# Timing of the softplus and dt jobs on ScalarE and GpSimd inside the layer 1 scan loop

A Trainium2 kernel in raw Bass, reviewed for correctness before it was run.

## The reference

~~~python
import numpy as np
import jax
import jax.numpy as jnp
def _softmax(x, axis=-1):
    return jax.nn.softmax(x, axis=axis)
def _gelu(x):
    return jax.nn.gelu(x, approximate=True)
def _silu(x):
    return jax.nn.silu(x)
def _sigmoid(x):
    return jax.nn.sigmoid(x)
def _layernorm(x, axis=-1, eps=1e-05):
    m = jnp.mean(x, axis=axis, keepdims=True)
    v = jnp.var(x, axis=axis, keepdims=True)
    return (x - m) / jnp.sqrt(v + eps)
def _scatter_add(tgt, idx, src, axis=0):
    return tgt.at[idx].add(src)
def _segment_sum(src, seg, n):
    return jax.ops.segment_sum(src, seg, n)
kernel_name = 'mk_cond_seq_d2_seqx_r2_06de17'
def setup_inputs(seed: int=0):
    np.random.seed(seed)
    _w = jnp.asarray
    def _rec_inputs():
        import jax
        import jax.numpy as jnp
        _rk = jax.random.key(seed)
        x = 7.22e-05 + 1 * jax.random.normal(jax.random.fold_in(_rk, 1), (8, 512, 512), jnp.float32)
        _lenS = 512 - jax.random.randint(jax.random.fold_in(_rk, 7), (8,), 0, max(1, 512 // 4) + 1, jnp.int32)
        _lenS2 = 512 - jax.random.randint(jax.random.fold_in(_rk, 8), (8,), 0, max(1, 512 // 4) + 1, jnp.int32)
        cond_2048 = 0.00782532 + 1.00527 * jax.random.normal(jax.random.fold_in(_rk, 11), (8, 1024), jnp.float32)
        _validS = jnp.arange(512)[None, :] < _lenS[:, None]
        _validS2 = jnp.arange(512)[None, :] < _lenS2[:, None]
        _causal = jnp.tril(jnp.ones((512, 512), dtype=bool))
        mask_BxSx1_fk1 = jnp.where(jnp.ones((8, 512, 1), dtype=bool), 1.0, 0.0).astype(jnp.float32)
        return (x, cond_2048, mask_BxSx1_fk1)
    x, cond_2048, mask_BxSx1_fk1 = _rec_inputs()
    def _L0_cond_setup():
        import jax, jax.numpy as jnp
        import numpy as np
        B, T, D, H, TE = (4, 1024, 512, 8, 1024)
        EPS = 1e-05
        def _ln(x, w, b):
            m = jnp.mean(x, axis=-1, keepdims=True)
            v = jnp.mean((x - m) ** 2, axis=-1, keepdims=True)
            return (x - m) * jax.lax.rsqrt(v + EPS) * w + b
        key = jax.random.key(seed)
        ks = jax.random.split(key, 16)
        s = 0.02
        inp = {'x': jax.random.normal(ks[0], (B, T, D), jnp.float32), 'emb': jax.random.normal(ks[1], (B, TE), jnp.float32), 'src_mask': (jax.random.uniform(ks[2], (B, T, 1)) > 0.2).astype(jnp.float32), 'num_head': H, 'ln_w': jnp.ones((D,), jnp.float32), 'ln_b': jnp.zeros((D,), jnp.float32), 'Wq': jax.random.normal(ks[3], (D, D), jnp.float32) * s, 'bq': jnp.zeros((D,), jnp.float32), 'Wk': jax.random.normal(ks[4], (D, D), jnp.float32) * s, 'bk': jnp.zeros((D,), jnp.float32), 'Wv': jax.random.normal(ks[5], (D, D), jnp.float32) * s, 'bv': jnp.zeros((D,), jnp.float32), 'W_emb': jax.random.normal(ks[6], (TE, 2 * D), jnp.float32) * s, 'b_emb': jnp.zeros((2 * D,), jnp.float32), 'ln2_w': jnp.ones((D,), jnp.float32), 'ln2_b': jnp.zeros((D,), jnp.float32), 'W_out': jax.random.normal(ks[7], (D, D), jnp.float32) * s, 'b_out': jnp.zeros((D,), jnp.float32)}
        return inp
    _L0_cond_all = _L0_cond_setup()
    _L0_cond_in = {k: v for k, v in _L0_cond_all.items() if k in ('ln_w', 'ln_b', 'Wq', 'bq', 'Wk', 'bk', 'Wv', 'bv', 'W_emb', 'b_emb', 'ln2_w', 'ln2_b', 'W_out', 'b_out')}
    del _L0_cond_all
    def _L1_cond_setup():
        import jax, jax.numpy as jnp
        import numpy as np
        D = 512
        DI = 1024
        N = 16
        DT_RANK = 64
        D_CONV = 4
        EPS = 1e-05
        def _layernorm(x, g, b):
            mu = jnp.mean(x, axis=-1, keepdims=True)
            var = jnp.mean((x - mu) ** 2, axis=-1, keepdims=True)
            return (x - mu) * jax.lax.rsqrt(var + EPS) * g + b
        def _mamba(xn, in_proj_w, conv_w, conv_b, x_proj_w, dt_proj_w, dt_proj_b, A_log, D_param, out_proj_w):
            b, sl, _ = xn.shape
            xz = jnp.einsum('bsd,ed->bse', xn, in_proj_w)
            x_in, z = jnp.split(xz, 2, axis=-1)
            xt = jnp.transpose(x_in, (0, 2, 1))
            u = jax.lax.conv_general_dilated(xt, conv_w[:, None, :], (1,), [(D_CONV - 1, 0)], feature_group_count=DI, dimension_numbers=('NCH', 'OIH', 'NCH')) + conv_b[None, :, None]
            u = jax.nn.silu(jnp.transpose(u, (0, 2, 1)))
            x_dbl = jnp.einsum('bsd,ed->bse', u, x_proj_w)
            dt_r, B, C = jnp.split(x_dbl, [DT_RANK, DT_RANK + N], axis=-1)
            dt = jax.nn.softplus(jnp.einsum('bsr,dr->bsd', dt_r, dt_proj_w) + dt_proj_b)
            A = -jnp.exp(A_log)
            def step(h, inp):
                dt_t, B_t, C_t, u_t = inp
                dA = jnp.exp(dt_t[:, :, None] * A)
                h = h * dA + (dt_t * u_t)[:, :, None] * B_t[:, None, :]
                y = jnp.einsum('bdn,bn->bd', h, C_t)
                return (h, y)
            seq = (jnp.transpose(dt, (1, 0, 2)), jnp.transpose(B, (1, 0, 2)), jnp.transpose(C, (1, 0, 2)), jnp.transpose(u, (1, 0, 2)))
            h0 = jnp.zeros((b, DI, N), xn.dtype)
            _, ys = jax.lax.scan(step, h0, seq)
            y = jnp.transpose(ys, (1, 0, 2)) + u * D_param
            y = y * jax.nn.silu(z)
            return jnp.einsum('bsd,ed->bse', y, out_proj_w)
        key = jax.random.key(seed)
        ks = jax.random.split(key, 16)
        s = lambda fan: 1.0 / np.sqrt(fan)
        inp = {'x': jax.random.normal(ks[0], (2, 1024, D), jnp.float32), 'c': jax.random.normal(ks[1], (2, 2 * D), jnp.float32), 'ln_g': jnp.ones((D,), jnp.float32), 'ln_b': jnp.zeros((D,), jnp.float32), 'ada_w': jax.random.normal(ks[2], (3 * D, 2 * D), jnp.float32) * s(2 * D), 'ada_b': jnp.zeros((3 * D,), jnp.float32), 'in_proj_w': jax.random.normal(ks[3], (2 * DI, D), jnp.float32) * s(D), 'conv_w': jax.random.normal(ks[4], (DI, D_CONV), jnp.float32) * s(D_CONV), 'conv_b': jnp.zeros((DI,), jnp.float32), 'x_proj_w': jax.random.normal(ks[5], (DT_RANK + 2 * N, DI), jnp.float32) * s(DI), 'dt_proj_w': jax.random.normal(ks[6], (DI, DT_RANK), jnp.float32) * s(DT_RANK), 'dt_proj_b': jax.random.uniform(ks[7], (DI,), jnp.float32, -4.0, -2.0), 'A_log': jnp.tile(jnp.log(jnp.arange(1, N + 1, dtype=jnp.float32)), (DI, 1)), 'D_param': jnp.ones((DI,), jnp.float32), 'out_proj_w': jax.random.normal(ks[8], (D, DI), jnp.float32) * s(DI)}
        return inp
    _L1_cond_all = _L1_cond_setup()
    _L1_cond_in = {k: v for k, v in _L1_cond_all.items() if k in ('ln_g', 'ln_b', 'ada_w', 'ada_b', 'in_proj_w', 'conv_w', 'conv_b', 'x_proj_w', 'dt_proj_w', 'dt_proj_b', 'A_log', 'D_param', 'out_proj_w')}
    del _L1_cond_all
    return {'x': x, 'cond_2048': cond_2048, 'mask_BxSx1_fk1': mask_BxSx1_fk1, 'L0_cond_ln_w': _L0_cond_in['ln_w'], 'L0_cond_ln_b': _L0_cond_in['ln_b'], 'L0_cond_Wq': _L0_cond_in['Wq'], 'L0_cond_bq': _L0_cond_in['bq'], 'L0_cond_Wk': _L0_cond_in['Wk'], 'L0_cond_bk': _L0_cond_in['bk'], 'L0_cond_Wv': _L0_cond_in['Wv'], 'L0_cond_bv': _L0_cond_in['bv'], 'L0_cond_W_emb': _L0_cond_in['W_emb'], 'L0_cond_b_emb': _L0_cond_in['b_emb'], 'L0_cond_ln2_w': _L0_cond_in['ln2_w'], 'L0_cond_ln2_b': _L0_cond_in['ln2_b'], 'L0_cond_W_out': _L0_cond_in['W_out'], 'L0_cond_b_out': _L0_cond_in['b_out'], 'L1_cond_ln_g': _L1_cond_in['ln_g'], 'L1_cond_ln_b': _L1_cond_in['ln_b'], 'L1_cond_ada_w': _L1_cond_in['ada_w'], 'L1_cond_ada_b': _L1_cond_in['ada_b'], 'L1_cond_in_proj_w': _L1_cond_in['in_proj_w'], 'L1_cond_conv_w': _L1_cond_in['conv_w'], 'L1_cond_conv_b': _L1_cond_in['conv_b'], 'L1_cond_x_proj_w': _L1_cond_in['x_proj_w'], 'L1_cond_dt_proj_w': _L1_cond_in['dt_proj_w'], 'L1_cond_dt_proj_b': _L1_cond_in['dt_proj_b'], 'L1_cond_A_log': _L1_cond_in['A_log'], 'L1_cond_D_param': _L1_cond_in['D_param'], 'L1_cond_out_proj_w': _L1_cond_in['out_proj_w']}
def reference(x, cond_2048, mask_BxSx1_fk1, L0_cond_ln_w, L0_cond_ln_b, L0_cond_Wq, L0_cond_bq, L0_cond_Wk, L0_cond_bk, L0_cond_Wv, L0_cond_bv, L0_cond_W_emb, L0_cond_b_emb, L0_cond_ln2_w, L0_cond_ln2_b, L0_cond_W_out, L0_cond_b_out, L1_cond_ln_g, L1_cond_ln_b, L1_cond_ada_w, L1_cond_ada_b, L1_cond_in_proj_w, L1_cond_conv_w, L1_cond_conv_b, L1_cond_x_proj_w, L1_cond_dt_proj_w, L1_cond_dt_proj_b, L1_cond_A_log, L1_cond_D_param, L1_cond_out_proj_w):
    import jax
    import jax.numpy as jnp
    def _L0_cond_ref(x, emb, src_mask, num_head, ln_w, ln_b, Wq, bq, Wk, bk, Wv, bv, W_emb, b_emb, ln2_w, ln2_b, W_out, b_out):
        import jax, jax.numpy as jnp
        import numpy as np
        B, T, D, H, TE = (4, 1024, 512, 8, 1024)
        EPS = 1e-05
        def _ln(x, w, b):
            m = jnp.mean(x, axis=-1, keepdims=True)
            v = jnp.mean((x - m) ** 2, axis=-1, keepdims=True)
            return (x - m) * jax.lax.rsqrt(v + EPS) * w + b
        b, t, d = x.shape
        h = num_head
        dh = d // h
        xn = _ln(x, ln_w, ln_b)
        q = xn @ Wq + bq
        k = xn @ Wk + bk + (1.0 - src_mask) * -1000000.0
        q = jax.nn.softmax(q.reshape(b, t, h, dh), axis=-1)
        k = jax.nn.softmax(k.reshape(b, t, h, dh), axis=1)
        v = ((xn @ Wv + bv) * src_mask).reshape(b, t, h, dh)
        att = jnp.einsum('bnhd,bnhl->bhdl', k, v)
        y = jnp.einsum('bnhd,bhdl->bnhl', q, att).reshape(b, t, d)
        emb_out = (jax.nn.silu(emb) @ W_emb + b_emb)[:, None, :]
        scale, shift = jnp.split(emb_out, 2, axis=2)
        hh = _ln(y, ln2_w, ln2_b) * (1.0 + scale) + shift
        hh = jax.nn.silu(hh) @ W_out + b_out
        return x + hh
    def _L1_cond_ref(x, c, ln_g, ln_b, ada_w, ada_b, in_proj_w, conv_w, conv_b, x_proj_w, dt_proj_w, dt_proj_b, A_log, D_param, out_proj_w):
        import jax, jax.numpy as jnp
        import numpy as np
        D = 512
        DI = 1024
        N = 16
        DT_RANK = 64
        D_CONV = 4
        EPS = 1e-05
        def _layernorm(x, g, b):
            mu = jnp.mean(x, axis=-1, keepdims=True)
            var = jnp.mean((x - mu) ** 2, axis=-1, keepdims=True)
            return (x - mu) * jax.lax.rsqrt(var + EPS) * g + b
        def _mamba(xn, in_proj_w, conv_w, conv_b, x_proj_w, dt_proj_w, dt_proj_b, A_log, D_param, out_proj_w):
            b, sl, _ = xn.shape
            xz = jnp.einsum('bsd,ed->bse', xn, in_proj_w)
            x_in, z = jnp.split(xz, 2, axis=-1)
            xt = jnp.transpose(x_in, (0, 2, 1))
            u = jax.lax.conv_general_dilated(xt, conv_w[:, None, :], (1,), [(D_CONV - 1, 0)], feature_group_count=DI, dimension_numbers=('NCH', 'OIH', 'NCH')) + conv_b[None, :, None]
            u = jax.nn.silu(jnp.transpose(u, (0, 2, 1)))
            x_dbl = jnp.einsum('bsd,ed->bse', u, x_proj_w)
            dt_r, B, C = jnp.split(x_dbl, [DT_RANK, DT_RANK + N], axis=-1)
            dt = jax.nn.softplus(jnp.einsum('bsr,dr->bsd', dt_r, dt_proj_w) + dt_proj_b)
            A = -jnp.exp(A_log)
            def step(h, inp):
                dt_t, B_t, C_t, u_t = inp
                dA = jnp.exp(dt_t[:, :, None] * A)
                h = h * dA + (dt_t * u_t)[:, :, None] * B_t[:, None, :]
                y = jnp.einsum('bdn,bn->bd', h, C_t)
                return (h, y)
            seq = (jnp.transpose(dt, (1, 0, 2)), jnp.transpose(B, (1, 0, 2)), jnp.transpose(C, (1, 0, 2)), jnp.transpose(u, (1, 0, 2)))
            h0 = jnp.zeros((b, DI, N), xn.dtype)
            _, ys = jax.lax.scan(step, h0, seq)
            y = jnp.transpose(ys, (1, 0, 2)) + u * D_param
            y = y * jax.nn.silu(z)
            return jnp.einsum('bsd,ed->bse', y, out_proj_w)
        ada = jnp.einsum('bc,ec->be', jax.nn.silu(c), ada_w) + ada_b
        shift, scale, gate = jnp.split(ada, 3, axis=1)
        xn = _layernorm(x, ln_g, ln_b)
        xn = xn * (1.0 + scale[:, None, :]) + shift[:, None, :]
        x_ssm = _mamba(xn, in_proj_w, conv_w, conv_b, x_proj_w, dt_proj_w, dt_proj_b, A_log, D_param, out_proj_w)
        return x + gate[:, None, :] * x_ssm
    x = _L0_cond_ref(x, cond_2048, mask_BxSx1_fk1, 8, L0_cond_ln_w, L0_cond_ln_b, L0_cond_Wq, L0_cond_bq, L0_cond_Wk, L0_cond_bk, L0_cond_Wv, L0_cond_bv, L0_cond_W_emb, L0_cond_b_emb, L0_cond_ln2_w, L0_cond_ln2_b, L0_cond_W_out, L0_cond_b_out)
    x = _L1_cond_ref(x, cond_2048, L1_cond_ln_g, L1_cond_ln_b, L1_cond_ada_w, L1_cond_ada_b, L1_cond_in_proj_w, L1_cond_conv_w, L1_cond_conv_b, L1_cond_x_proj_w, L1_cond_dt_proj_w, L1_cond_dt_proj_b, L1_cond_A_log, L1_cond_D_param, L1_cond_out_proj_w)
    return x
_drawn_inputs = setup_inputs
def setup_inputs(seed=0):
    import zlib
    import numpy as np
    out = dict(_drawn_inputs(seed))
    spreads = {'L0_cond_ln_w': (1.0, 0.6),
     'L0_cond_ln_b': (0.0, 0.1),
     'L0_cond_bq': (0.0, 0.8),
     'L0_cond_bk': (0.0, 0.8),
     'L0_cond_bv': (0.0, 0.1),
     'L0_cond_b_emb': (0.0, 0.1),
     'L0_cond_ln2_w': (1.0, 0.2),
     'L0_cond_ln2_b': (0.0, 0.269),
     'L0_cond_b_out': (0.0, 0.1),
     'L1_cond_ln_g': (1.0, 0.2),
     'L1_cond_ln_b': (0.0, 0.1),
     'L1_cond_ada_b': (0.0, 0.1),
     'L1_cond_conv_b': (0.0, 0.1),
     'L1_cond_D_param': (1.0, 0.2)}
    factors = {'L0_cond_Wq': 8.0, 'L0_cond_Wk': 8.0}
    for name, (base, spread) in spreads.items():
        noise = np.random.default_rng([zlib.crc32(name.encode()), seed]).standard_normal(out[name].shape)
        drawn = base * np.exp(spread * noise) if base else spread * noise
        out[name] = jnp.asarray(drawn.astype(out[name].dtype))
    for name, factor in factors.items():
        out[name] = (out[name] * factor).astype(out[name].dtype)
    return out
~~~

## The kernel before

This version passed the check below.

Parts that the change does not touch are left out, as marked.

~~~python
from contextlib import ExitStack
import concourse.bass as bass
from concourse import mybir
F32 = mybir.dt.float32
ALU = mybir.AluOpType
ACT = mybir.ActivationFunctionType
AX = mybir.AxisListType
P = 128
EPS = 1e-5
MASK_BIAS = 1e6
def build(nc, d):
    B, T, D = d["x"].shape
    TT, DT = T // P, D // P
    H = 8
    DH = D // H
    PAIRS = H // 2
    KC = d["cond"].shape[1]
    DI = d["w_out2"].shape[0]
    CT = DI // P
    N = 16
    R = 64
    XP = R + 2 * N
    NU = 2
    UN = N // NU
    NG = 4
    GN = N // NG
    WR = 4
    UB = CT * UN
# ... lines 29 to 35 left out
    NCOL = at
    assert NCOL == d["cols"].shape[1]
    ctx = ExitStack()
    with ctx:
        def sb(name, n):
            return ctx.enter_context(nc.sbuf_tensor(name, [P, n], F32))
        def sem(name):
            return ctx.enter_context(nc.semaphore(name))
# ... lines 44 to 81 left out
        TD = TT * D
        ARENA = 37888
# ... lines 84 to 114 left out
        bankA = ctx.enter_context(nc.psum_tensor("bankA", [P, 4, 512], F32))
        bankB = ctx.enter_context(nc.psum_tensor("bankB", [P, 4, 512], F32))
# ... lines 117 to 119 left out
        S = {n: sem(n) for n in (
# ... lines 121 to 132 left out
        STEPS = [["D1", "Z1", "O0", "O1a"], ["D2", "O1b", "Z2", "O2"], ["D3", "Z3", "O3", "I0"],
                 ["D4", "Z4", "I1", "I2", "I3"], ["D5", "Z5", "I4", "I5"], ["D6", "Z6", "I6", "I7"],
                 ["D7", "Z7", "P"], ["D8", "Z8"]]
        PRODUCTS = {"D": 1, "Z": DT, "O": CT, "I": DT, "P": CT}
        def has(name, first, last):
            return not (first and name[0] == "O") and not (last and (name[0] in "IP" or name[1:] == str(CT)))
        def batch_jobs(first, last):
            return [n.rstrip("a") for step in STEPS for n in step if n[-1] != "b" and has(n.rstrip("ab"), first, last)]
        def spread(c, first, last):
            seq = []
            for n in STEPS[c]:
                name, kt = n.rstrip("ab"), PRODUCTS[n[0]]
                ks = range(kt // 2) if n[-1] == "a" else range(kt // 2, kt) if n[-1] == "b" else range(kt)
                if has(name, first, last):
                    seq += [(name, k) for k in ks]
            return [[x for n, x in enumerate(seq) if n * UN // len(seq) == k] for k in range(UN)]
        def read_at(late, kinds, first, last):
            out = [[] for _ in range(UB)]
            for c in range(CT):
                for e, part in enumerate(spread(c, first, last)):
                    for name, k in part:
                        if k == PRODUCTS[name[0]] - 1 and name[0] in kinds:
                            out[min(c * UN + e + late, UB - 1)].append(name)
            return out
        DVE_AHEAD, ACT_AHEAD, POOL_AHEAD = 3, 4, 3
        JOBS_A_BATCH = len(batch_jobs(False, False))
        number, n = {}, 0
        pre = [f"I{j}" for j in range(CT)] + ["P", "D0", "Z0"]
        for copy, jobs in (("pre", pre), ("first", batch_jobs(True, False)), ("odd", batch_jobs(False, False)),
                           ("even", batch_jobs(False, False))):
            for j in jobs:
                number[copy, j] = n
                n += 1
        n += (B // 2 - 2) * 2 * JOBS_A_BATCH
        for copy, jobs in (("last", batch_jobs(False, True)), ("post", ["O0", "O1", "O2", "O3"])):
            for j in jobs:
                number[copy, j] = n
# ... lines 170 to 174 left out
        COPIES_LOOP = [("odd", 1), ("even", 2)]
# ... lines 176 to 182 left out
        def l1_iterations(eng, body):
            body("first", 0, 0, 0, True, False)
            with eng.Fori(0, B // 2 - 1) as it:
                for copy, off in COPIES_LOOP:
                    body(copy, it, it * 2 + off, off % 2, False, False)
            body("last", 0, B - 1, (B - 1) % 2, False, True)
        def started(b):
            return not (isinstance(b, int) and b == 0)
        BY_LAST_USE = (1, 2, 3, 0)
# ... lines 192 to 195 left out
        def _(sp_):
# ... lines 197 to 248 left out
            def load_bc(b):
# ... lines 250 to 254 left out
                for g in range(NG):
                    rows = d["bc_d"].rearrange("n t -> (n t)").rearrange("(a m) -> a m", a=1)
                    if started(b):
                        sp_.wait_ge(S["bx_done"], UB * b - UN + 2 * (g + 1))
                        sp_.sem_inc(S["sync_passed"], 1)
                    sp_.dma_start(a_bb[:, g * GN * T:(g + 1) * GN * T], rows[:, g * GN * T:(g + 1) * GN * T].to_broadcast([P, GN * T])).then_inc(b_in[g], 16)
                    if started(b):
                        sp_.wait_ge(S["hc_done"], UB * b - UN + 2 * (g + 1))
                        sp_.sem_inc(S["sync_passed"], 1)
                    sp_.dma_start(a_cb[:, g * GN * T:(g + 1) * GN * T], rows[:, (N + g * GN) * T:(N + (g + 1) * GN) * T].to_broadcast([P, GN * T])).then_inc(c_in[g], 16)
# ... lines 265 to 284 left out
            load_bc(0)
            def l1(copy, it, b, par, first, last):
                if not last:
                    if not first:
                        sp_.wait_ge(S["reduced"], UB * b)
                        sp_.sem_inc(S["sync_passed"], 1)
                    load_xm(b + 1, 1 - par)
                if not first:
                    outputs(b - 1)
                if not last:
                    load_bc(b + 1)
            l1_iterations(sp_, l1)
# ... lines 297 to 300 left out
        def _(pe):
# ... lines 302 to 439 left out
            def whole(copy, b, par, names):
                for name in names:
                    run(copy, 0, b, par, name, range(PRODUCTS[name[0]]))
            def l1(copy, it, b, par, first, last):
                for c in range(CT):
                    parts = spread(c, first, last)
                    for k in range(UN):
                        u = UB * b + c * UN + k
                        pe.wait_ge(S["hc_done"], u + 1)
                        if k == 0 and not (first and c == 0):
                            pe.wait_ge(S["y_raw"], CT * b + c)
                        for n in range(NU):
                            mm = pe.matmul(ybank, ident[:, :], work[:, (c * UN + k) % WR, n, :],
                                           start=(k == 0 and n == 0), stop=(k == UN - 1 and n == NU - 1))
                        mm.then_inc(S["reduced"], 1)
                        for name in dict.fromkeys(n for n, _ in parts[k]):
# ... lines 456 to 462 left out
        def _(act):
# ... lines 464 to 480 left out
                        act.wait_ge(S["xnT_mm"], DT * i + m + 1)
                        act.activation(xnT[:, m, :], bankA[:, m, :], ACT.Identity, scale=cols[:, col["ln_w"] + m:col["ln_w"] + m + 1],
                                       bias=cols[:, col["ln_b"] + m:col["ln_b"] + m + 1]).then_inc(S["xnT_sb"], 1)
                    if not started(i):
                        act.wait_ge(S["cond_in"], 16)
                        act.activation(cond[:, :], cond[:, :], ACT.Silu).then_inc(S["cond_act"], 1)
                    for m in range(DT):
                        act.wait_ge(S["kmax_done"], DT * i + m + 1)
                        act.activation(ekT[:, m, :], ekT[:, m, :], ACT.Exp, bias=nkmax[:, m:m + 1], accum_out=ksum[:, m:m + 1]).then_inc(S["k_exp"], 1)
                if prev and not cur_:
                    conv_starts(range(3))
                if prev:
                    act.wait_ge(S["cur0_set"], 2 * i)
                    for m in range(DT):
                        act.wait_ge(S["yT_mm"], DT * (i - 1) + m + 1)
                        if m == 0 and not second(i):
                            act.wait_ge(S["wo_mm"], TT * (i - 1))
                        act.activation(sT[:, m, :], bankA[:, m, :], ACT.Silu, scale=cur[:, m:m + 1], bias=cur[:, DT + m:DT + m + 1]).then_inc(S["sT_done"], 1)
                if prev and not cur_:
                    for j in range(3):
                        conv_silu(0, 0, j)
                    conv_starts(range(3, CT))
                if cur_:
                    for t in range(TT):
                        act.wait_ge(S["q_shift"], TT * i + t + 1)
                        act.activation(q_sb[:, t, :], q_sb[:, t, :], ACT.Exp).then_inc(S["q_exp"], 1)
                if prev:
                    act.wait_ge(S["ln3_norm"], 4 * i)
                    for t in range(TT):
                        if not second(i):
                            act.wait_ge(S["xhT_mm"], DT * (i - 1))
                        act.activation(xh[:, t, :], xr[:, t, :], ACT.Identity, scale=rstd3[:, t:t + 1], bias=nmr3[:, t:t + 1]).then_inc(S["xh_done"], 1)
                if cur_:
                    for m in range(DT):
                        act.wait_ge(S["eqT_mm"], DT * i + m + 1)
                        act.activation(eqT[:, m, :], bankB[:, m, :], ACT.Identity).then_inc(S["eqT_sb"], 1)
                    if prev:
                        xh_out(i)
                    if nxt:
                        normalise0(i + 1)
                    else:
                        condition(0, 0)
                    act.wait_ge(S["ln2_norm"], 4 * (i + 1))
                    for t in range(TT):
                        act.activation(y_sb[:, t, :], y_sb[:, t, :], ACT.Identity, scale=rstd2[:, t:t + 1], bias=nmr2[:, t:t + 1]).then_inc(S["yn_done"], 1)
                else:
                    xh_out(i)
            def condition(b, par):
                act.wait_ge(S["cur1_set"], 2 * (b + 1))
                act.wait_ge(S["xm_in"], 16 * (b + 1))
                for m in range(DT):
                    act.activation(xmT[par][:, m, :], xmT[par][:, m, :], ACT.Identity, scale=cur[:, 3 * DT + m:3 * DT + m + 1],
                                   bias=cur[:, 4 * DT + m:4 * DT + m + 1]).then_inc(S["xmT_done"], 1)
            def conv_start(copy, it, name, b, npar):
                j = int(name[1])
                bank, before = job(copy, it, name)
                act.wait_ge(filled[bank], before + 1)
                act.activation(uy[npar][:, j, :], gbank[bank], ACT.Identity, scale=cols[:, col["conv_w"] + 4 * j + 3:col["conv_w"] + 4 * j + 4],
                               bias=cols[:, col["conv_b"] + j:col["conv_b"] + j + 1]).then_inc(S["conv_a"], 1)
            def conv_silu(b, npar, j):
                act.wait_ge(S["conv_tap"], 3 * (CT * b + j + 1))
                act.activation(uy[npar][:, j, :], uy[npar][:, j, :], ACT.Silu).then_inc(S["u_done"], 1)
            def evacuate_P(copy, it, b):
                bank, before = job(copy, it, "P")
                act.wait_ge(filled[bank], before + 1)
                if started(b):
                    act.wait_ge(S["bcd_stored"], 16 * b)
                act.activation(xd[0:XP, :], gbank[bank][0:XP, :], ACT.Identity).then_inc(S["xd_done"], 1)
                act.wait_ge(S["xd_done"], b + 1)
                act.sem_inc(freed[bank], 1)
            def softplus(copy, it, name, tile):
                bank, before = job(copy, it, name)
                c = int(name[1]) % CT
                bias = cols[:, col["dt_b"] + c:col["dt_b"] + c + 1]
                act.wait_ge(filled[bank], before + 1)
                if started(tile):
                    act.wait_ge(S["dt_done"], tile)
                    act.wait_ge(S["dtu_done"], tile)
                act.activation(dt[:, c % 2, :], gbank[bank], ACT.Relu, bias=bias)
                act.activation(sp, gbank[bank], ACT.Abs, bias=bias).then_inc(S["sp_step"], 1)
                act.wait_ge(S["sp_step"], 3 * tile + 1)
                act.sem_inc(freed[bank], 1)
                act.activation(sp, sp, ACT.Exp, scale=-1.0).then_inc(S["sp_step"], 1)
                act.wait_ge(S["sp_step"], 3 * tile + 2)
                act.activation(sp, sp, ACT.Ln, bias=1.0).then_inc(S["sp_step"], 1)
            def silu_z(copy, it, name, tile):
                bank, before = job(copy, it, name)
                act.wait_ge(filled[bank], before + 1)
                if not (isinstance(tile, int) and tile < 2):
                    act.wait_ge(S["y_done"], tile - 1)
                act.activation(sz[:, int(name[1]) % 2, :], gbank[bank], ACT.Silu).then_inc(S["sz_done"], 1)
                act.wait_ge(S["sz_done"], tile + 1)
                act.sem_inc(freed[bank], 1)
            def conv_starts(tiles):
                for j in tiles:
                    conv_start("pre", 0, f"I{j}", 0, 0)
            normalise0(0)
            l0_iterations(act, l0)
            for j in range(3, CT):
                conv_silu(0, 0, j)
            evacuate_P("pre", 0, 0)
            act.wait_ge(S["dA_zeroed"], 1)
            softplus("pre", 0, "D0", 0)
            silu_z("pre", 0, "Z0", 0)
            def l1(copy, it, b, par, first, last):
                reads = read_at(ACT_AHEAD, "DIPZ", first, last)
                convs = read_at(DVE_AHEAD, "I", first, last)
                silus_to = 0
                for c in range(CT):
                    tile = CT * b + c
                    for k in range(UN):
                        u = UB * b + c * UN + k
                        if k == 0:
                            act.wait_ge(S["dt_done"], tile + 1)
                        if not (first and c == 0 and k < 2):
                            act.wait_ge(S["scanned"], u - 1)
                        for n in range(NU):
                            s = neg_a[:, c * N + NU * k + n:c * N + NU * k + n + 1]
                            e = act.activation(dA[:, k % 2, n, 1:T], dt[:, c % 2, 1:T], ACT.Exp, scale=s)
                        e.then_inc(S["a_ready"], 1)
                        for name in reads[c * UN + k]:
                            if name[0] == "D":
                                softplus(copy, it, name, CT * b + int(name[1]))
                            elif name[0] == "I":
                                conv_start(copy, it, name, b + 1, 1 - par)
                            elif name[0] == "P":
                                evacuate_P(copy, it, b + 1)
                            else:
                                silu_z(copy, it, name, CT * b + int(name[1]))
                                unit = c * UN + k
                                for conv in convs[silus_to:unit]:
                                    for j in conv:
                                        conv_silu(b + 1, 1 - par, int(j[1]))
                                silus_to = unit
                        if k == 5 and not last and c == 0:
                            condition(b + 1, 1 - par)
            l1_iterations(act, l1)
        @block.vector
        def _(dve):
            def column(name, j):
                return cols[:, col[name] + j:col[name] + j + 1]
            def moments(src, st, m_v, s, before):
                for t in range(TT):
                    e = dve.bn_stats(st[:, 6 * t:6 * t + 6], src[:, t, :])
                e.then_inc(s, 1)
                dve.wait_ge(s, before + 1)
                dve.memset(spare[:, :], 0.0)
                for t in range(TT):
                    e = dve.bn_aggr(m_v[:, 2 * t:2 * t + 2], st[:, 6 * t:6 * t + 6])
                e.then_inc(s, 1)
            dve.memset(a_att, 0.0).then_inc(S["pre_step"], 1)
            dve.wait_ge(S["x_in"], 16)
            moments(xn, stats, mv, S["ln_step"], 0)
            dve.wait_ge(S["nega"], 1)
            dve.tensor_scalar(neg_a[:, :], neg_a[:, :], -1.0, None, ALU.mult).then_inc(S["nega"], 1)
            def columns():
                v = embv[:, :].rearrange("p (m b) -> p m b", m=2 * DT)
                a = adav[:, :].rearrange("p (m b) -> p m b", m=2 * DT)
                def vec(name, n=DT):
                    return cols[:, col[name]:col[name] + n].rearrange("p (m a) -> p m a", a=1).to_broadcast([P, n, B])
                dve.wait_ge(S["emb_mm"], 1)
                dve.tensor_tensor(v, bankA[:, 1, 0:2 * DT * B].rearrange("p (m b) -> p m b", b=B), vec("b_emb", 2 * DT), ALU.add).then_inc(S["emb_col"], 1)
                dve.wait_ge(S["ada_mm"], 1)
                dve.tensor_tensor(a, bankA[:, 2, 0:2 * DT * B].rearrange("p (m b) -> p m b", b=B), vec("b_ada", 2 * DT), ALU.add).then_inc(S["ada_col"], 1)
                dve.wait_ge(S["gate_b_in"], 16)
                dve.tensor_tensor(gate_sb[0:B, :], bankA[0:B, 3, :], gate_b[0:B, :], ALU.add).then_inc(S["gate_row"], 1)
                dve.wait_ge(S["emb_col"], 1)
                dve.wait_ge(S["ada_col"], 1)
                by_batch = lambda x: x[:, :].rearrange("p (b m) -> p m b", b=B)
                for n, (out_scale, out_shift, scale, shift, w, b) in enumerate((
                        (scale0, shift0, v[:, 0:DT, :], v[:, DT:, :], "ln2_w", "ln2_b"),
                        (scale1, shift1, a[:, DT:, :], a[:, 0:DT, :], "g1", "b1"))):
                    dve.tensor_scalar(scale, scale, 1.0, None, ALU.add).then_inc(S["pre_step"], 1)
                    dve.wait_ge(S["pre_step"], 4 * n + 2)
                    dve.tensor_tensor(by_batch(out_scale), scale, vec(w), ALU.mult).then_inc(S["pre_step"], 1)
                    dve.tensor_tensor(by_batch(out_shift), scale, vec(b), ALU.mult).then_inc(S["pre_step"], 1)
                    dve.wait_ge(S["pre_step"], 4 * n + 4)
                    dve.tensor_tensor(by_batch(out_shift), by_batch(out_shift), shift, ALU.add).then_inc(S["pre_step"], 1)
                dve.wait_ge(S["pre_step"], 9)
            def heads(x):
                return x.rearrange("p (h e) -> p h e", h=H)
            def spread(x, n):
                return x.rearrange("p (h a) -> p h a", a=1).to_broadcast([P, H, n])
            def l0(i, prev, cur_, nxt):
                begun = started(i)
                if prev:
                    if not second(i):
                        dve.wait_ge(S["sT_done"], DT * (i - 1))
                    dve.tensor_copy(cur[:, 0:DT], scale0[:, bass.ds((i - 1) * DT, DT)]).then_inc(S["cur0_set"], 1)
                    dve.tensor_copy(cur[:, DT:2 * DT], shift0[:, bass.ds((i - 1) * DT, DT)]).then_inc(S["cur0_set"], 1)
                if cur_:
                    if begun:
                        dve.wait_ge(S["mbv_done"], i)
                    else:
                        dve.wait_ge(S["cols_in"], 16)
                    dve.tensor_copy(cur[:, 2 * DT:3 * DT], cols[:, bass.ds(i * TT + col["mask"], TT)]).then_inc(S["curm_set"], 1)
                    dve.wait_ge(S["mask_in"], 16 * (i + 1))
                    dve.tensor_scalar(maskrow, maskrow, 1.0, MASK_BIAS, ALU.subtract, ALU.mult).then_inc(S["maskb_done"], 1)
                    for m in range(DT):
                        dve.wait_ge(S["kT_mm"], DT * i + m + 1)
                        if m == 0:
                            dve.wait_ge(S["maskb_done"], i + 1)
                            if begun:
                                dve.wait_ge(S["ekt_mm"], TT * i)
                        dve.scalar_tensor_tensor(ekT[:, m, :], bankB[:, m, :], column("bk", m), maskrow, ALU.add, ALU.add).then_inc(S["kb_done"], 1)
                        dve.wait_ge(S["kb_done"], DT * i + m + 1)
                        dve.tensor_reduce(nkmax[:, m:m + 1], ekT[:, m, :], AX.X, ALU.max, negate=True).then_inc(S["kmax_done"], 1)
                    for t in range(TT):
                        dve.wait_ge(S["q_mm"], TT * i + t + 1)
                        if t == 0:
                            dve.wait_ge(S["bc_in"], 48)
                            if begun:
                                dve.wait_ge(S["eqT_mm"], DT * i)
                        dve.tensor_tensor(q_sb[:, t, :], bankB[:, t, :], bq_bc, ALU.add).then_inc(S["q_biased"], 1)
                        dve.wait_ge(S["q_biased"], TT * i + t + 1)
                        dve.tensor_reduce(nqmax[:, t, :], heads(q_sb[:, t, :]), AX.X, ALU.max, negate=True).then_inc(S["q_max"], 1)
                if prev and not cur_:
                    for j in range(CT // 2):
                        taps("pre", 0, f"I{j}", 0, 0)
                if prev:
                    dve.wait_ge(S["xr_biased"], i)
                    for t in range(TT):
                        dve.wait_ge(S["wo_mm"], TT * (i - 1) + t + 1)
                        dve.tensor_tensor(xr[:, t, :], bankA[:, t, :], xr[:, t, :], ALU.add).then_inc(S["x1_done"], 1)
                    dve.wait_ge(S["x1_done"], TT * i)
                    moments(xr, stats3, mv3, S["ln3_step"], 2 * (i - 1))
# ... lines 707 to 761 left out
            def make_dtu(b, par, c):
# ... lines 763 to 766 left out
                if c or started(b):
                    dve.wait_ge(S["bx_done"], tile * UN)
                dve.tensor_tensor(dtu, dt[:, c % 2, :], uy[par][:, c, :], ALU.mult).then_inc(S["dtu_done"], 1)
                dve.wait_ge(S["dtu_done"], tile + 1)
            def times_b(b, c, k, started_):
                u = UB * b + c * UN + k
                if started_:
                    dve.wait_ge(S["reduced"], u - WR + 1)
                if c == 0 and k % 2 == 0:
                    dve.wait_ge(b_in[k // 2], 16 * (b + 1))
                two = dtu.rearrange("p (a t) -> p a t", a=1).to_broadcast([P, NU, T])
                dve.tensor_tensor(work[:, (c * UN + k) % WR, :, :], two, b_bc[:, NU * k:NU * (k + 1), :], ALU.mult).then_inc(S["bx_done"], 1)
            def gate_y(b, par, c):
                dve.wait_ge(S["reduced"], UB * b + (c + 1) * UN)
                dve.scalar_tensor_tensor(uy[par][:, c, :], uy[par][:, c, :], column("d_par", c), ybank, ALU.mult, ALU.add).then_inc(S["y_raw"], 1)
            def output(copy, it, name, b):
# ... lines 783 to 786 left out
                    dve.wait_ge(S["gbc_in"], 16 * (b + 1))
                n = TT * b + t
                if t or started(b):
                    dve.wait_ge(S["res_added"], n)
                dve.tensor_tensor(o_tmp, gbank[bank], gate_bc, ALU.mult).then_inc(S["o_scaled"], 1)
                dve.wait_ge(S["o_scaled"], n + 1)
                dve.sem_inc(freed[bank], 1)
            l0_iterations(dve, l0)
            dve.wait_ge(S["xhT_sb"], DT * B)
            dve.memset(dA[:, :, :, 0:1], 0.0).then_inc(S["dA_zeroed"], 1)
            make_dtu(0, 0, 0)
            times_b(0, 0, 0, False)
            def l1(copy, it, b, par, first, last):
                reads = read_at(DVE_AHEAD, "IO", first, last)
                for c in range(CT):
                    for k in range(UN):
                        if k < UN - 1:
                            times_b(b, c, k + 1, not (first and c == 0 and k + 1 < WR))
                        elif c < CT - 1:
                            make_dtu(b, par, c + 1)
                            times_b(b, c + 1, 0, True)
                        elif not last:
                            make_dtu(b + 1, 1 - par, 0)
                            times_b(b + 1, 0, 0, True)
                        if k == 2:
                            if c > 0:
                                gate_y(b, par, c - 1)
                            elif not first:
                                gate_y(b - 1, 1 - par, CT - 1)
                        u = UB * b + c * UN + k
                        w = work[:, (c * UN + k) % WR, :, :].rearrange("p n t -> p (n t)")
                        dve.wait_ge(S["bx_done"], u + 1)
                        dve.wait_ge(S["a_ready"], u + 1)
                        dve.tensor_tensor_scan(w, dA[:, k % 2, :, :].rearrange("p n t -> p (n t)"), w, 0.0, ALU.mult, ALU.add).then_inc(S["scanned"], 1)
                        if not last and c == 0 and k == 2:
                            condition_columns(b + 1)
                        for name in reads[c * UN + k]:
                            if name[0] == "I":
                                taps(copy, it, name, b + 1, 1 - par)
                            else:
                                output(copy, it, name, b - 1)
            l1_iterations(dve, l1)
            gate_y(B - 1, (B - 1) % 2, CT - 1)
            for t in range(TT):
                output("post", 0, f"O{t}", B - 1)
        @block.gpsimd
        def _(pool):
            pool.memset(ident[:, :], 0.0).then_inc(S["ident_made"], 1)
            pool.wait_ge(S["ident_made"], 1)
            pool.affine_select(out=ident[:, :], in_=ident[:, :], compare_op=ALU.not_equal, fill=1.0, base=0,
                               pattern=[[-1, P]], channel_multiplier=1).then_inc(S["ident_made"], 1)
            pool.memset(minus_half[:, :], -0.5).then_inc(S["half_made"], 1)
            pool.memset(eps_col[:, :], EPS).then_inc(S["half_made"], 1)
            pool.memset(zero_col[:, :], 0.0).then_inc(S["half_made"], 1)
            pool.wait_ge(S["half_made"], 3)
            def norm_factors(m_v, rs, nm, made, s, n):
                pairs = m_v[:, :].rearrange("p (t two) -> p t two", two=2)
                pool.wait_ge(made, 2 * (n + 1))
                pool.tensor_tensor(var_eps[:, :], pairs[:, :, 1], eps_col[:, :], ALU.add).then_inc(s, 1)
                pool.wait_ge(s, 4 * n + 1)
                pool.tensor_tensor(rs[:, :], var_eps[:, :], minus_half[:, :], ALU.pow).then_inc(s, 1)
                pool.wait_ge(s, 4 * n + 2)
                pool.tensor_tensor(nm[:, :], pairs[:, :, 0], rs[:, :], ALU.mult).then_inc(s, 1)
                pool.wait_ge(s, 4 * n + 3)
                pool.tensor_tensor(nm[:, :], zero_col[:, :], nm[:, :], ALU.subtract).then_inc(s, 1)
            norm_factors(mv, rstd, nmr, S["ln_step"], S["ln_norm"], 0)
            pool.wait_ge(S["bc_in"], 48)
            def l0(i, prev, cur_, nxt):
                if cur_:
                    pool.wait_ge(S["curm_set"], i + 1)
                    if started(i):
                        pool.wait_ge(S["att_mm"], i)
                    for t in range(TT):
                        e = pool.tensor_tensor(v_sb[:, t, :], bv_bc, cur[:, 2 * DT + t:2 * DT + t + 1].to_broadcast([P, D]), ALU.mult)
                    e.then_inc(S["mbv_done"], 1)
                if prev:
                    pool.wait_ge(S["xr_in"], 16 * i)
                    pool.tensor_tensor(xr, xr, bo_bc.rearrange("p (a n) -> p a n", a=1).to_broadcast([P, TT, D]), ALU.add).then_inc(S["xr_biased"], 1)
                if cur_:
                    for t in range(TT):
                        pool.wait_ge(S["q_max"], TT * i + t + 1)
                        q = q_sb[:, t, :].rearrange("p (h e) -> p h e", h=H)
                        m = nqmax[:, t, :].rearrange("p (h a) -> p h a", a=1).to_broadcast([P, H, DH])
                        pool.tensor_tensor(q, q, m, ALU.add).then_inc(S["q_shift"], 1)
                if prev:
                    norm_factors(mv3, rstd3, nmr3, S["ln3_step"], S["ln3_norm"], i - 1)
                if nxt:
                    norm_factors(mv, rstd, nmr, S["ln_step"], S["ln_norm"], i + 1)
                if cur_:
                    norm_factors(mv2, rstd2, nmr2, S["ln2_step"], S["ln2_norm"], i)
            l0_iterations(pool, l0)
            def add_dt(tile, c):
                pool.wait_ge(S["sp_step"], 3 * (tile + 1))
                pool.tensor_tensor(dt[:, c % 2, :], dt[:, c % 2, :], sp, ALU.add).then_inc(S["dt_done"], 1)
            def gate(b, par, c):
                tile = CT * b + c
                pool.wait_ge(S["y_raw"], tile + 1)
                pool.wait_ge(S["sz_done"], tile + 1)
                pool.tensor_tensor(uy[par][:, c, :], uy[par][:, c, :], sz[:, c % 2, :], ALU.mult).then_inc(S["y_done"], 1)
            def residual(b, t):
                pool.wait_ge(S["o_scaled"], TT * b + t + 1)
                pool.wait_ge(res_in[t % 2], 16 * (2 * b + t // 2 + 1))
                pool.tensor_tensor(res[:, t % 2, :], res[:, t % 2, :], o_tmp, ALU.add).then_inc(S["res_added"], 1)
            add_dt(0, 0)
            def l1(copy, it, b, par, first, last):
                dts = read_at(ACT_AHEAD + 2, "D", first, last)
                outs = read_at(POOL_AHEAD, "O", first, last)
                for c in range(CT):
                    for k in range(UN):
                        u = UB * b + c * UN + k
                        pool.wait_ge(S["scanned"], u + 1)
                        if c == 0 and k % 2 == 0:
                            pool.wait_ge(c_in[k // 2], 16 * (b + 1))
                        w = work[:, (c * UN + k) % WR, :, :]
                        pool.tensor_tensor(w, w, c_bc[:, NU * k:NU * (k + 1), :], ALU.mult).then_inc(S["hc_done"], 1)
                        if k == 2:
                            if c > 0:
                                gate(b, par, c - 1)
                            elif not first:
                                gate(b - 1, 1 - par, CT - 1)
                        for name in dts[c * UN + k]:
                            add_dt(CT * b + int(name[1]), int(name[1]) % CT)
                        for name in outs[c * UN + k]:
                            residual(b - 1, int(name[1]))
            l1_iterations(pool, l1)
            gate(B - 1, (B - 1) % 2, CT - 1)
            for t in range(TT):
                residual(B - 1, t)
IN = ("x", "mask", "cond", "cols", "wk", "wq", "wv", "wo", "bq", "bv", "b_out", "w_emb", "w_ada", "gate_b",
      "w_in", "w_out2", "w_xp", "w_dt")
def kernel(**inputs):
    import numpy as np
    import concourse.bacc as bacc
    from concourse.bass_utils import run_bass_kernel_spmd
    a = {k: np.asarray(v) for k, v in inputs.items()}
    L0, L1 = "L0_cond_", "L1_cond_"
    def col(v):
        return v.reshape(-1, 128).T
    def col2(w):
        return w.reshape(-1, 128, w.shape[1]).transpose(1, 0, 2).reshape(128, -1)
    B, T, D = a["x"].shape
    cols = np.concatenate([
        col(a[L0 + "ln_w"]), col(a[L0 + "ln_b"]), col(a[L0 + "bk"]), col(a[L0 + "b_emb"]), col(a[L0 + "ln2_w"]),
        col(a[L0 + "ln2_b"]), col(a[L1 + "ln_g"]), col(a[L1 + "ln_b"]), col(a[L1 + "ada_b"]), col2(a[L1 + "conv_w"]),
        col(a[L1 + "conv_b"]), col(a[L1 + "dt_proj_b"]), col2(a[L1 + "A_log"]), col(a[L1 + "D_param"]),
        col(a["mask_BxSx1_fk1"].reshape(-1))], axis=1)
    arrays = {
        "x": a["x"], "mask": a["mask_BxSx1_fk1"].reshape(B, T),
        "cond": a["cond_2048"].reshape(B, -1, 128).transpose(2, 1, 0), "cols": cols,
        "wk": a[L0 + "Wk"], "wq": a[L0 + "Wq"], "wv": a[L0 + "Wv"], "wo": a[L0 + "W_out"],
        "bq": a[L0 + "bq"], "bv": a[L0 + "bv"], "b_out": a[L0 + "b_out"], "w_emb": a[L0 + "W_emb"],
        "w_ada": a[L1 + "ada_w"].T, "gate_b": a[L1 + "ada_b"][2 * D:],
        "w_in": a[L1 + "in_proj_w"].T, "w_out2": a[L1 + "out_proj_w"].T, "w_xp": a[L1 + "x_proj_w"].T,
        "w_dt": a[L1 + "dt_proj_w"].T}
    nc = bacc.Bacc("TRN2", target_bir_lowering=False, num_devices=1)
    d = {}
    for name in IN:
        arrays[name] = np.ascontiguousarray(arrays[name])
        d[name] = nc.dram_tensor("in_" + name, arrays[name].shape, F32, kind="ExternalInput").ap()
    d["out"] = nc.dram_tensor("out", (B, T, D), F32, kind="ExternalOutput").ap()
    d["x1"] = nc.dram_tensor("x1_d", (B, T, D), F32, kind="Internal").ap()
    d["xh"] = nc.dram_tensor("xh_d", (B, D, T), F32, kind="Internal").ap()
    d["bc_d"] = nc.dram_tensor("bc_d", (32, T), F32, kind="Internal").ap()
    d["gate_d"] = nc.dram_tensor("gate_d", (B, D), F32, kind="Internal").ap()
    build(nc, d)
    r = run_bass_kernel_spmd(nc, [{"in_" + n: arrays[n] for n in IN}], core_ids=[0])
    return r.results[0]["out"]
~~~

## The change

The change gives the dt projection jobs (`D1` to `D8`) their own schedule, one unit earlier than the other ScalarE evacuations. ScalarE runs `softplus` at `ACT_AHEAD - 1` units after the product and ahead of the other reads in its slot, and GpSimd's `add_dt` moves from `ACT_AHEAD + 2` to `ACT_AHEAD + 1`. The next tile's `dt` should then be ready sooner, leaving more slack before `make_dtu` at the end of each eight-unit step.

~~~diff
--- before.py
+++ after.py
@@ -582,9 +582,9 @@
             act.wait_ge(S["dA_zeroed"], 1)
             softplus("pre", 0, "D0", 0)
             silu_z("pre", 0, "Z0", 0)
             def l1(copy, it, b, par, first, last):
-                reads = read_at(ACT_AHEAD, "DIPZ", first, last)
+                reads, dts = read_at(ACT_AHEAD, "IPZ", first, last), read_at(ACT_AHEAD - 1, "D", first, last)
                 convs = read_at(DVE_AHEAD, "I", first, last)
                 silus_to = 0
                 for c in range(CT):
                     tile = CT * b + c
@@ -597,9 +597,9 @@
                         for n in range(NU):
                             s = neg_a[:, c * N + NU * k + n:c * N + NU * k + n + 1]
                             e = act.activation(dA[:, k % 2, n, 1:T], dt[:, c % 2, 1:T], ACT.Exp, scale=s)
                         e.then_inc(S["a_ready"], 1)
-                        for name in reads[c * UN + k]:
+                        for name in dts[c * UN + k] + reads[c * UN + k]:
                             if name[0] == "D":
                                 softplus(copy, it, name, CT * b + int(name[1]))
                             elif name[0] == "I":
                                 conv_start(copy, it, name, b + 1, 1 - par)
@@ -888,9 +888,9 @@
                 pool.wait_ge(res_in[t % 2], 16 * (2 * b + t // 2 + 1))
                 pool.tensor_tensor(res[:, t % 2, :], res[:, t % 2, :], o_tmp, ALU.add).then_inc(S["res_added"], 1)
             add_dt(0, 0)
             def l1(copy, it, b, par, first, last):
-                dts = read_at(ACT_AHEAD + 2, "D", first, last)
+                dts = read_at(ACT_AHEAD + 1, "D", first, last)
                 outs = read_at(POOL_AHEAD, "O", first, last)
                 for c in range(CT):
                     for k in range(UN):
                         u = UB * b + c * UN + k
~~~

## The check

The check is the build for the chip, then a run in the instruction-level simulator with its race detector on. The run must end, and the outputs must be finite and agree with the reference within bounds. The ways it can end:

A. it passes
B. a data race: two accesses to the same memory (SBUF, PSUM or DRAM) that nothing orders, a PSUM bank conflict among them
C. a semaphore race: a wait that different increments can meet, or an increment or clear that is not ordered with a wait and can change what the wait sees
D. deadlock or hang: instructions wait on each other for ever, whether the build finds the cycle, the simulator stops, or the run times out
E. NaN or inf turns up in an output or on the way
F. wrong values: finite, but they differ from the reference by more than the check allows
G. a read of memory that was never written or still holds another tile's data, or an access out of bounds
H. the build refuses the kernel: no space, an operand or instruction that the hardware rules do not allow, or a check of the builder such as low-precision accumulation
I. the chip stops the program with an error

## The review, before the run

Sizes: `CT` = 8, `UN` = 8, `UB` = 64. `D` comes first in every step, so its single product has e = 0. ScalarE's softplus for `D{c+1}` moves from slot 8c+4 to 8c+3, and GpSimd's `add_dt` from 8c+6 to 8c+5.

**Buffers of the moved work.**
- `sp` is a single buffer. `softplus` waits `act.wait_ge(S["dt_done"], tile)`, so the previous `add_dt` has finished reading it. Safe.
- `dt[:, c % 2, :]` was last used by tile-2. GpSimd's and VectorE's uses are covered by `dt_done` and `dtu_done` at `tile`. ScalarE's own Exp reads ended at unit 8c-1, and `scanned` waits follow them. Safe.
- `add_dt` waits `sp_step` for 3·(tile+1). Each softplus still gives three increments, so the counts match on every trip.
- `add_dt` at unit 8c+5 follows ScalarE's slot 8c+3, which needs scans only up to unit 8c+1. `make_dtu` at k = 7 comes later. No cycle here.

**Order inside a ScalarE slot.** The loop is now `for name in dts[c * UN + k] + reads[c * UN + k]`. At slot 8c+3, `reads` with lateness 4 holds any job that ended at e = 7 of step c-1. Such a job used to run before `D`; now it runs after it. The slots concerned are:
- Slot 27: `D4` before `I0`.
- Slot 35: `D5` before `I3`.
- Slot 43: `D6` before `I5`.
- Slot 51: `D7` before `I7`.
- Slot 59: `D8` before `P`.

For the `I` jobs, `D` needs only a free bank and `xd` of the current batch. The job just before it in PE order could block it only if the two shared a bank, which rotation over several `gbank`s should prevent. These four look safe.

**Slot 59, worked out.** Step 6 is `["D7", "Z7", "P"]`, with 1+4+8 = 13 products. The last `P` product has n = 12, and 12·8//13 = 7, so its slot is 48+7+4 = 59. `D8` is in step 7 at e = 0, so its slot is 56+0+3 = 59. The list there is `["D8", "P"]`.

`D8` is tile `CT*b + 8`, which is dt tile 0 of batch b+1. Its operand is the dt rank rows of `xd` for batch b+1. Those rows are written by `evacuate_P(copy, it, b + 1)`, which runs on ScalarE as the `P` entry. The prologue shows the same order: `"P", "D0", "Z0"`, with `evacuate_P` ahead of `softplus`.

PE's job body is not shown. The earlier version passed with correct values and no race, so PE must hold `D8` until that evacuation, through `xd_done` or something following it.

The chain in the `first` copy:
- ScalarE at unit 59 enters `softplus` for `D8` and stops at `act.wait_ge(filled[bank], before + 1)`.
- PE at `D8`, after unit 56's reduction, waits for `xd` of batch 1. `xd_done` is 1 from the prologue.
- Only `evacuate_P` raises it, and that is behind ScalarE's blocked wait.

The other engines then drain and stop. `reduced` stays at 57, so `times_b` for unit 61, which needs 58, blocks VectorE after scan 59. GpSimd then waits for `scanned` 61. Nothing external breaks the cycle.

Before the change `P` was at 59 and `D8` at 60. ScalarE reached 59 needing only scan 57, which PE's stall at unit 56 does not hold back, so that order completed.

**Other checks.**
- `last` drops `P` and `D8`, so it has no such pair. `first` and both looped copies have it, so the stop comes in batch 0.
- The `convs` and `silus_to` logic is driven by `Z` entries, whose order against `I` is unchanged.
- No shape, dtype, PSUM size or arithmetic changes. Nothing is newly read before it is written.

The place that deserves the least trust is slot 59, where `D8` now precedes the `P` it depends on.

Chances: A 3%, B 1%, C 1%, D 93%, E 0.5%, F 0.5%, G 0.5%, H 0.3%, I 0.2%.

Forecast: D

## The result

The version deadlocked.

~~~text
DeadlockException: Deadlock detected!
simulate(): machine quiescent with 46 timeline(s) still parked — deadlock:
  core 0 I-183: parked on SemWait { wait: SyncWait { sync_type: semaphore, id: 195, ant_name: Some("xd_done"), wait_mode: sem_ge_imm, wait_value: Some(2), wait_reg: None }, receive_overhead_ns: 0 }
  core 0 I-1886: parked on DeviceAcquire { device: Engine { engine: PE, component: WAIT_STAGE }, role: OTHER, parts: DeviceParts { mask: 65535, mode: 0 } }
  core 0 I-1886: parked on SemWait { wait: SyncWait { sync_type: semaphore, id: 195, ant_name: Some("xd_done"), wait_mode: sem_ge_imm, wait_value: Some(2), wait_reg: None }, receive_overhead_ns: 29 }
  core 0 I-1888: parked on DeviceAcquire { device: Engine { engine: PE, component: WAIT_STAGE }, role: OTHER, parts: DeviceParts { mask: 65535, mode: 0 } }
  core 0 I-1889: parked on DeviceAcquire { device: Engine { engine: PE, component: WAIT_STAGE }, role: OTHER, parts: DeviceParts { mask: 65535, mode: 0 } }
  core 0 I-1891: parked on DeviceAcquire { device: Engine { engine: PE, component: WAIT_STAGE }, role: OTHER, parts: DeviceParts { mask: 65535, mode: 0 } }
  core 0 I-1893: parked on DeviceAcquire { device: Engine { engine: PE, component: WAIT_STAGE }, role: OTHER, parts: DeviceParts { mask: 65535, mode: 0 } }
  core 0 I-1894: parked on DeviceAcquire { device: Engine { engine: PE, component: WAIT_STAGE }, role: OTHER, parts: DeviceParts { mask: 65535, mode: 0 } }
  core 0 I-1896: parked on DeviceAcquire { device: Engine { engine: PE, component: WAIT_STAGE }, role: OTHER, parts: DeviceParts { mask: 65535, mode: 0 } }
  core 0 I-1897: parked on DeviceAcquire { device: Engine { engine: PE, component: WAIT_STAGE }, role: OTHER, parts: DeviceParts { mask: 65535, mode: 0 } }
  core 0 I-1898: parked on DeviceAcquire { device: Engine { engine: PE, component: ISSUE_QUEUE }, role: OTHER, parts: DeviceParts { mask: 65535, mode: 0 } }
  core 0 I-4012: parked on SemWait { wait: SyncWait { sync_type: semaphore, id: 184, ant_name: Some("filled0"), wait_mode: sem_ge_imm, wait_value: Some(18), wait_reg: None }, receive_overhead_ns: 4 }
  core 0 I-6666: parked on SemWait { wait: SyncWait { sync_type: semaphore, id: 177, ant_name: Some("reduced"), wait_mode: sem_ge_imm, wait_value: Some(58), wait_reg: None }, receive_overhead_ns: 7 }
  core 0 I-6668: parked on DeviceAcquire { device: Engine { engine: DVE, component: WAIT_STAGE }, role: OTHER, parts: DeviceParts { mask: 65535, mode: 0 } }
[cut]
~~~

## The repair

A later version passed the same check. Against the failing version:

~~~diff
--- before.py
+++ after.py
@@ -592,19 +592,19 @@
                         u = UB * b + c * UN + k
                         if k == 0:
                             act.wait_ge(S["dt_done"], tile + 1)
                         if not (first and c == 0 and k < 2):
                             act.wait_ge(S["scanned"], u - 1)
                         for n in range(NU):
                             s = neg_a[:, c * N + NU * k + n:c * N + NU * k + n + 1]
                             e = act.activation(dA[:, k % 2, n, 1:T], dt[:, c % 2, 1:T], ACT.Exp, scale=s)
                         e.then_inc(S["a_ready"], 1)
-                        for name in dts[c * UN + k] + reads[c * UN + k]:
+                        for name in reads[c * UN + k] + dts[c * UN + k]:
                             if name[0] == "D":
                                 softplus(copy, it, name, CT * b + int(name[1]))
                             elif name[0] == "I":
                                 conv_start(copy, it, name, b + 1, 1 - par)
                             elif name[0] == "P":
                                 evacuate_P(copy, it, b + 1)
                             else:
                                 silu_z(copy, it, name, CT * b + int(name[1]))
                                 unit = c * UN + k
~~~

## Why

**The lines that cause it.** The change gives `D` its own lateness with `read_at(ACT_AHEAD - 1, "D", first, last)`. It then runs that list first with `for name in dts[c * UN + k] + reads[c * UN + k]:`. Either edit alone leaves `P` ahead of `D8`: before the change their slots were 59 and 60, and in the repair they share slot 59 with `P` first.

**Slots.** `P` belongs to step 6, `["D7", "Z7", "P"]`, which has 1 + 4 + 8 = 13 products. Its last product has n = 12, and 12·8//13 = 7, so with lateness 4 its slot is 48 + 7 + 4 = 59. `D8` opens step 7 at e = 0, so with lateness 3 its slot is 56 + 0 + 3 = 59. ScalarE's list there is `["D8", "P"]`.

**Code order on each engine, in copy `first` (b = 0).**
- PE issues the last product of `P` after unit 55's reduction. `D8` comes after unit 56's reduction, and unit 57's reduction after that.
- ScalarE, after its Exp for unit 59, reaches `softplus` for `D8`. `evacuate_P(copy, it, b + 1)` comes after it.

**Who waits for whom.**
- PE stops before `D8` on `xd_done` ≥ 2, shown by I-1886, which is parked on that semaphore and on PE's WAIT_STAGE. The prologue's `evacuate_P` raised `xd_done` to 1, and only the next `evacuate_P` raises it to 2.
- ScalarE stops in `softplus` at `act.wait_ge(filled[bank], before + 1)`, which only PE's `D8` can satisfy. The message shows I-4012 on `filled0` ≥ 18.
- The two waits form a closed cycle.

The value 18 fits. `pre` has 11 jobs, and `D8` is the 24th of the 25 in `first`, so its number is 34. If jobs alternate over two banks, it uses bank 0 after 17 earlier jobs.

**The other engines.** PE's last completed reduction is unit 56, so `reduced` is 57. VectorE's `times_b` for unit 61 waits for 61 − 4 + 1 = 58, which is I-6666's wait.

**The repair.** Its one changed line is `for name in reads[c * UN + k] + dts[c * UN + k]:`. Slot 59 becomes `["P", "D8"]`. `evacuate_P` does not need `D8`: it waits for its own bank's fill and `bcd_stored`, then raises `xd_done` to 2. PE then runs `D8` and `softplus` proceeds. This removes the cycle rather than silencing the check, and the later version passed.

The repair keeps `ACT_AHEAD - 1` for `D` and GpSimd's `ACT_AHEAD + 1`, so GpSimd's line has nothing to do with the fault. By the slot arithmetic, a lateness of `ACT_AHEAD - 2` would put `D8` at 58, before `P` whatever the list order (not run).

**Not settled.** The source line of PE's `xd_done` wait and the bank assignment are among the lines left out. I-183, also parked on `xd_done` ≥ 2, cannot be tied to an engine from the text, and the message is cut. No run shows whether the earlier `softplus` saves time.

## On a chip

The fault would hang the chip too: on each of the two engines its wait stands in program order ahead of the instruction that would raise the other's semaphore, so neither semaphore can rise. The Trainium skill's "Debugging Trainium Hangs" lists an unsatisfiable set of semaphore waits as a cause of hangs, reported as `NRT_TIMEOUT` or status 1204; the cycle itself rests on the code and the tool message, and no chip run is shown.

## The review in hindsight

The review was right. The deciding step was to compute both slots with numbers, find `["D8", "P"]` at 59, and ask what `D8` reads. It took the order `"P", "D0", "Z0"` in the prologue as evidence that `D` depends on `evacuate_P`. It then followed the stall to `reduced` at 57 and a wait for 58; the message shows that wait still parked, which agrees with 57.

PE's wait was inferred, because the job body is left out. The inference was sound: a version that passed must order that read.

One closure was right but not worked out. The four `I` pairs were dismissed with "which rotation over several `gbank`s should prevent". Job numbers from `batch_jobs` would have done better for `first`: `I0` is 17 and `D4` is 18, so they are adjacent and fall in different banks under any rotation in job order over two or more banks.

## What to carry to other kernels

When a schedule change moves one kind of job on an in-order engine, compute the old and new slot of every job and list the pairs whose order flips. For each flipped pair, check whether the job that now comes first waits on another engine that needs the one now behind it. Look at jobs that serve the next batch, such as `P` and `D8` here, because their dependency crosses the step boundary. Where two such jobs share a slot, the order of list concatenation is part of the synchronisation.
